# A change to a kernel

A Trainium2 kernel in raw Bass. Each change is traced through the code before it is run; then its result is given, and at the end why.

## The inputs

From the reference program:

~~~python
kernel_name = 'mk_recurrent_d1_jaxref_r8_2c53a2'
~~~

The reference program's inputs, by name, type and shape:

~~~text
L0_attn_x: float32 [1, 2048, 128]
L0_attn_Wv: float32 [128, 128]
L0_attn_Wk: float32 [128, 128]
L0_attn_Wq: float32 [128, 128]
L0_attn_Wo: float32 [128, 128]
L0_attn_bo: float32 [128]
L0_ffn_Wqkv: float32 [6, 128, 3072]
L0_ffn_q_scale: float32 [6, 64]
L0_ffn_k_scale: float32 [6, 64]
L0_ffn_Wo: float32 [6, 1024, 128]
L0_ffn_ln_g: float32 [6, 128]
L0_ffn_ln_b: float32 [6, 128]
L0_ffn_W1: float32 [6, 128, 682]
L0_ffn_b1: float32 [6, 682]
L0_ffn_W2: float32 [6, 341, 128]
L0_ffn_b2: float32 [6, 128]
~~~

## The kernel

This version passes the check below. Parts that the changes do not touch are left out, as marked.

~~~python
from contextlib import ExitStack
import numpy as np
import concourse.bass as bass
from concourse import mybir
F32 = mybir.dt.float32
F32R = mybir.dt.float32r
BF16 = mybir.dt.bfloat16
ALU = mybir.AluOpType
ACT = mybir.ActivationFunctionType
AX = mybir.AxisListType
P = 128
SEQ = 2048
DIM = 128
TILES = SEQ // P
BANK = 512
# ... lines 16 to 20 left out
RING = 3
ROUND = 4 * (4 * TILES + 2)
LEAD = 20
PSLOTS = 8
PVLAG = 2
VCOL = 32
DEPTH = 6
NH = 16
HD = 64
PAIRS = NH // 2
WIN = 32
NWIN = P // WIN
KEYS = 2 * WIN
INNER = NH * HD
FF = int(DIM * 4 * 2 / 3)
FFT = 3
FFL = FF - (FFT - 1) * P
STEPS = DEPTH * TILES
EPS = 1e-5
LAST = 5
def need(eng, sem, value):
    if not isinstance(value, int) or value > 0:
        eng.wait_ge(sem, value)
def layer_of(n):
    l = n // TILES if isinstance(n, int) else (n >> 4)
    return l if isinstance(n, int) else l.with_bounds(min_val=0, max_val=DEPTH - 1)
# ... lines 47 to 52 stand in the diff
        return persistent.enter_context(nc.sbuf_tensor(name, shape, dt))
# ... lines 54 to 60 stand in the diff
            wout = ctx.enter_context(nc.sbuf_tensor("wout", [P, DIM], F32))
# ... lines 62 to 70 stand in the diff
            return ctx.enter_context(nc.sbuf_tensor(name, shape, dt))
        def sem(name):
            return ctx.enter_context(nc.semaphore(name))
        xin = sb("xin", [P, TILES, DIM])
        xc = sb("xc", [P, TILES, DIM])
        sq = sb("sq", [P, TILES, DIM])
        mean = sb("mean", [P, TILES])
        std = sb("std", [P, TILES])
        rstd = sb("rstd", [P, TILES])
        w = sb("w_in", [P, 3, DIM])
        split = sb("split", [P, 4, SEQ], F32R)
        ps = ctx.enter_context(nc.psum_tensor("psA", [P, 8, BANK], F32))
        x_in, w_in, cst_in, stored = sem("x_in"), sem("w_in_s"), sem("cst_in"), sem("stored")
        v_sum, v_mean, v_xc, v_var, v_rstd, v_xn = (sem(f"v_{n}") for n in ("sum", "mean", "xc", "var", "rstd", "xn"))
        a_sq, p_xt, a_xt, p_qk, v_hi, v_lo, p_v, a_v = (
            sem(n) for n in ("a_sq", "p_xt", "a_xt", "p_qk", "v_hi", "v_lo", "p_v", "a_v"))
        g_zero, a_std = sem("g_zero"), sem("a_std")
        block = ctx.enter_context(nc.Block())
        @block.sync
        def _(sp):
            sp.dma_start(xin[:], x[0].rearrange("(t p) d -> p t d", p=P)).then_inc(x_in, 16)
            sp.dma_start(ident[:], eye).then_inc(cst_in, 16)
            for n, src in enumerate((wq, wk, wv)):
                sp.dma_start(w[:, n, :], src).then_inc(w_in, 16)
            sp.dma_start(wout[:], wo).then_inc(cst_in, 16)
            sp.dma_start(bout[:], bo.rearrange("(d a) -> d a", a=1)).then_inc(cst_in, 16)
            for n in range(4):
                sp.wait_ge(v_hi if n % 2 == 0 else v_lo, 4 * (n // 2 + 1))
                sp.dma_start(scratch[n], split[:, n, :].bitcast(F32)).then_inc(stored, 16)
            sp.wait_ge(stored, 64)
        @block.gpsimd
        def _(pool):
            pool.memset(X[:, 0:1], 0.0).then_inc(g_zero, 1)
# ... lines 104 to 129 left out
        def _(act):
            act.wait_ge(v_xc, 1)
            act.activation(sq[:], xc[:], ACT.Square).then_inc(a_sq, 1)
            act.wait_ge(v_rstd, 1)
            act.activation(std[:], rstd[:], ACT.Sqrt).then_inc(a_std, 1)
            for c in range(4):
                act.wait_ge(p_xt, c + 1)
                act.activation(X[:, 1 + c * BANK:1 + (c + 1) * BANK], ps[:, c, :], ACT.Copy).then_inc(a_xt, 1)
            for c in range(4):
                act.wait_ge(p_v, c + 1)
                act.activation(vtok[:, 4 * c:4 * c + 4, :], ps[:, c, :].rearrange("p (t d) -> p t d", t=4),
                               ACT.Copy).then_inc(a_v, 1)
# ... lines 142 to 178 left out
def stage_b(nc, scratch, max_scratch, ident, vtok, otok):
    WARM = 20
    TOTAL = GH * TILES
    with ExitStack() as ctx:
        def sb(name, shape, dt=F32):
            return ctx.enter_context(nc.sbuf_tensor(name, shape, dt))
        def pb(name, shape):
            return ctx.enter_context(nc.psum_tensor(name, shape, F32))
        def sem(name):
            return ctx.enter_context(nc.semaphore(name))
# ... lines 189 to 192 left out
        prob = sb("prob", [P, PSLOTS, SEQ])
        part = sb("part", [P, 2, TILES, 4])
# ... lines 195 to 207 left out
        p_exp, a_exp, p_pv, a_oacc, p_ot, v_rden = (
            sem(n) for n in ("p_exp", "a_exp", "p_pv", "a_oacc", "p_otr", "v_rdenB"))
        slots = ring_slots()
        LOADS = 9
        block = ctx.enter_context(nc.Block())
# ... lines 213 to 252 left out
        def _(pool):
            pool.memset(zero2[:].bitcast(F32), 0.0).then_inc(g_init, 1)
            pool.memset(vs[:], 0.0).then_inc(g_init, 1)
            pool.wait_ge(g_init, 2)
            pool.memset(vs[:, :, :, GD:GD + 1], 1.0).then_inc(g_init, 1)
            pool.wait_ge(g_init, 3)
            def values(h, b):
                pool.tensor_copy(vs[:, b, :, 0:GD], vtok[:, :, bass.ds(h * GD, GD)]).then_inc(g_vs, 1)
            values(0, 0)
            values(1, 1)
            with pool.Fori(1, GH // 2) as hh:
                for b in range(2):
                    pool.wait_ge(p_pv, TILES * (hh * 2 + b - 1))
                    values(hh * 2 + b, b)
# ... lines 267 to 306 left out
            def step(w, k, lead):
                if not (isinstance(w, int) and w + LEAD >= TOTAL):
                    reduce_tile(w + LEAD, k + LEAD, lead)
                if k % TILES == PVLAG and k > PVLAG:
                    finish_head(lead * 4 + (k // TILES - 1), k // TILES - 1)
                if k % TILES == MAXSTEP and k < TOTAL - TILES:
                    split_max(lead * 4 + (k // TILES + 1), k // TILES + 1)
# ... lines 314 to 317 left out
            def step(w, k, lead):
                for half in range(2):
                    act.wait_ge(p_exp, w * 2 + half + 1)
                    if k >= PSLOTS:
                        act.wait_ge(p_pv, lead * (4 * TILES) + (k - PSLOTS + 1))
                    act.activation(prob[:, k % PSLOTS, half * 2 * BANK:(half + 1) * 2 * BANK],
                                   ps_exp[:, half, :], ACT.Exp, scale=GD ** -0.5).then_inc(a_exp, 1)
                if k % TILES == 1 and k > 1:
                    save_o(lead * 4 + (k // TILES - 1), k > TILES + 1)
# ... lines 327 to 334 left out
        def _(pe):
# ... lines 336 to 386 left out
            def step(w, k, lead):
                ahead = not (isinstance(w, int) and w + LEAD >= TOTAL)
                if ahead:
                    max_scores(w + LEAD, k + LEAD, 0, lead)
                    max_scores(w + LEAD, k + LEAD, 1, lead)
                exp_scores(w, k, 0)
                exp_scores(w, k, 1)
                if ahead:
                    max_scores(w + LEAD, k + LEAD, 2, lead)
                    max_scores(w + LEAD, k + LEAD, 3, lead)
                if k >= PVLAG:
                    value_products(w, k)
                if k % TILES == PVLAG and k > PVLAG:
                    turn_o(lead * 4 + (k // TILES - 1), k // TILES - 1, lead)
                if k % TILES == MAXSTEP and k < TOTAL - TILES:
                    turn_max(lead * 4 + (k // TILES + 1), k // TILES + 1, lead)
            walk(pe, step)
# ... lines 404 to 417 stand in the diff
                last = pe.transpose(ps[:, t // 4, t % 4 * P:(t % 4 + 1) * P], otok[:, t, :], ident[:])
                if t % 4 == 3:
                    last.then_inc(p_t, 1)
            for c in range(4):
                pe.wait_ge(a_t, c + 1)
                pe.matmul(ps[:, 4 + c, :], wout[:], ot[:, c * BANK:(c + 1) * BANK],
                          start=True, stop=True).then_inc(p_w, 1)
        @block.scalar
        def _(act):
            for c in range(4):
                act.wait_ge(p_t, c + 1)
                act.activation(ot[:, c * BANK:(c + 1) * BANK], ps[:, c, :], ACT.Copy).then_inc(a_t, 1)
        @block.vector
        def _(dve):
            for c in range(4):
# ... lines 433 to 446 stand in the diff
        scales = sb("scales", [P, DEPTH, 4, HD])
        gcol = sb("gcol", [P, DEPTH])
        bcol = sb("bcol", [P, DEPTH])
        b2col = sb("b2col", [P, DEPTH])
        b1col = sb("b1col", [P, 2, FFT, DEPTH])
        rope_sb = sb("rope_sb", [P, TILES, 4, HD])
        cscale = sb("cscale", [P, 1])
        mask_f = sb("mask_f", [P, 2, KEYS])
        mask_b = sb("mask_b", [P, 2, KEYS], BF16)
        ident_b = sb("ident_b", [P, P], BF16)
        mean_w = sb("mean_w", [P, P])
# ... lines 458 to 463 stand in the diff
        rot2 = sb("rot2", [P, 2, INNER])
        rotn = sb("rotn", [P, 2, INNER])
# ... lines 466 to 479 stand in the diff
        pT = sb("pT", [P, PAIRS, P])
        on = sb("on", [P, INNER])
# ... lines 482 to 493 stand in the diff
        w_qkv, w_o, w_1, w_2, vmoved = sem("w_qkv"), sem("w_o"), sem("w_1"), sem("w_2"), sem("vmoved")
        g_memset, v_memset, v_cst = sem("g_memset"), sem("v_memset"), sem("v_cst")
# ... lines 496 to 518 stand in the diff
        def upto(value):
# ... lines 520 to 533 stand in the diff
                    sp.dma_start(wo_sb[s * HD:(s + 1) * HD], src[s]).then_inc(w_o, 16)
            def load_1(l):
                for a in range(2):
                    sp.dma_start(w1_sb[:, a, 0:FF], lw1[l, :, a * FF:(a + 1) * FF]).then_inc(w_1, 16)
            def load_2(l):
                for j in range(FFT):
                    rows = P if j < FFT - 1 else FFL
                    sp.dma_start(w2_sb[0:rows, j, :], lw2[l, j * P:j * P + rows, :]).then_inc(w_2, 16)
            def move_v(n, r, first=False):
# ... lines 543 to 549 left out
                for s in range(2):
                    half = slice(s * PAIRS * HD, (s + 1) * PAIRS * HD)
                    row = s * KEYS
                    dst = vwin[:].rearrange("p c s q d -> p c s (q d)")
                    sp.dma_start(dst[row:row + WIN, 0:1, s, :], prev[P - WIN:P, :, half]).then_inc(vmoved, 16)
                    sp.dma_start(dst[row + WIN:row + KEYS, 0:1, s, :], cur[0:WIN, :, half]).then_inc(vmoved, 16)
# ... lines 556 to 566 stand in the diff
                sp.wait_ge(p_a, l * TILES)
                load_1(l)
                move_v(l * TILES + 2, 2)
                sp.wait_ge(p_w2, l * TILES)
                load_2(l)
# ... lines 572 to 593 stand in the diff
        def _(pool):
            pool.dma_start(rope_sb[:], rope).then_inc(cst, 16)
            pool.dma_start(cscale[:], carry_scale).then_inc(cst, 16)
            pool.dma_start(mask_f[:], mask).then_inc(cst, 16)
            pool.memset(vwin[:], 0.0).then_inc(g_memset, 1)
# ... lines 599 to 601 left out
            pool.wait_ge(par, NPAR * 16)
            pool.wait_ge(v_memset, 4)
            def shift(dst, src, t, before, done, n):
                at = t * P
                pool.tensor_copy(dst[0:P // 2, :], src[0:P // 2, bass.ds(at + 1, P)])
                for s_before, value in before:
                    need(pool, s_before, value)
                pool.tensor_copy(dst[P // 2:P, :], src[P // 2:P, bass.ds(at, P)]).then_inc(done, 1)
# ... lines 610 to 622 stand in the diff
                        pool.tensor_tensor(rot[:, part], rot[:, part], rot2[:, part], ALU.add).then_inc(add, 1)
# ... lines 624 to 630 stand in the diff
                        pool.tensor_tensor(rotn[:, part].rearrange("p (h d) -> p h d", d=HD),
                                           rot[:, part].rearrange("p (h d) -> p h d", d=HD),
                                           rnorm[:, part].unsqueeze(2).broadcast_to([P, NH, HD]),
                                           ALU.mult).then_inc(mul, 1)
                if (n := on_tile(i, 3)) is not None:
# ... lines 636 to 648 stand in the diff
            dve.memset(w1_sb[:], 0.0).then_inc(v_memset, 1)
            dve.memset(w2_sb[:], 0.0).then_inc(v_memset, 1)
            dve.memset(eps[:], EPS)
            dve.memset(kT[:], 0.0).then_inc(v_memset, 1)
            dve.memset(mean_w[:], 1.0 / DIM).then_inc(v_memset, 1)
            dve.wait_ge(cst, 48)
            dve.tensor_copy(mask_b[:], mask_f[:]).then_inc(v_cst, 1)
            dve.tensor_copy(ident_b[:], ident[:]).then_inc(v_cst, 1)
            dve.wait_ge(par, NPAR * 16)
            dve.wait_ge(g_memset, 3)
            def rotate(part, ps):
# ... lines 660 to 664 left out
                for a, b in ((0, half), (half, 0)):
                    last = dve.tensor_tensor(r2[:, :, a:a + half], x3[:, :, b:b + half],
                                             tab[:, 2 * part + 1, a:a + half].unsqueeze(1)
                                             .broadcast_to([P, NH, half]), ALU.mult)
                return last
            def sum_squares(part, n, squares, s_sum):
# ... lines 671 to 688 stand in the diff
                    cols = bass.ds((n & (TILES - 1)) * P + 1, P)
                    dve.scalar_tensor_tensor(out=X[:, cols], in0=small[0][:, 0:P], scalar=b2col[:, bass.ds(l, 1)],
                                             in1=Y[:, cols], op0=ALU.add, op1=ALU.add).then_inc(v_x, 1)
                if (n := on_tile(i, 0)) is not None:
                    dve.wait_ge(a_sqk, n + 1)
                    need(dve, g_mulk, n)
                    rotate(1, big[1]).then_inc(v_k, 1)
# ... lines 696 to 702 stand in the diff
                    dve.tensor_reduce(den[:], prob[:].rearrange("p (h k) -> p h k", k=KEYS), AX.X,
# ... lines 704 to 735 stand in the diff
                    dve.wait_ge(p_pv, n + 1)
                    dve.wait_ge(v_rden, n + 1)
                    need(dve, p_ot, n)
                    dve.tensor_tensor(on[:].rearrange("p (h d) -> p h d", d=HD),
                                      big[2][:].rearrange("p (h d) -> p h d", d=HD),
                                      rden[:].unsqueeze(2).broadcast_to([P, NH, HD]), ALU.mult).then_inc(v_on, 1)
                if (n := on_tile(i, 4)) is not None:
                    l = layer_of(n)
                    dve.wait_ge(p_a, n + 1)
                    dve.wait_ge(a_gelu, n + 1)
# ... lines 746 to 755 stand in the diff
            for l in range(DEPTH):
                half = HD // 2
                for k, vec in ((0, lqs), (2, lks)):
                    row = vec[l].rearrange("(o d) -> o d", o=1)
                    act.dma_start(scales[:, l, k, :], row.broadcast_to([P, HD])).then_inc(par, 16)
# ... lines 761 to 766 left out
            for l in range(DEPTH):
                for a in range(2):
                    for j in range(FFT):
                        rows = P if j < FFT - 1 else FFL
                        src = lb1[l, a * FF + j * P:a * FF + j * P + rows].rearrange("(d o) -> d o", o=1)
# ... lines 772 to 785 stand in the diff
                    act.activation(sq[:, 0], big[0][:], ACT.Square).then_inc(a_sqq, 1)
                if (n := on_tile(i, 3)) is not None:
                    act.wait_ge(p_ot, n + 1)
                    need(act, p_wo, n)
                    copy(oT[:].rearrange("p q t -> p (q t)"), big[2][:]).then_inc(a_oT, 1)
                if (n := on_tile(i, 0)) is not None:
                    act.wait_ge(p_k, n + 1)
                    need(act, v_ssk, n)
                    act.activation(sq[:, 1], big[1][:], ACT.Square).then_inc(a_sqk, 1)
                if (n := on_tile(i, 1)) is not None:
                    act.wait_ge(p_tk, n + 1)
                    act.wait_ge(a_carry, n + 1)
                    for s in range(2):
                        rows = slice(s * HD, (s + 1) * HD)
                        last = copy(kT[rows, :, s, WIN:WIN + P], big[2][rows].rearrange("p (q t) -> p q t", t=P))
                    last.then_inc(a_kT, 1)
                if (n := on_tile(i, 2)) is not None:
                    act.wait_ge(p_pt, n + 1)
                    need(act, p_pv, n)
                    copy(pT[:].rearrange("p q t -> p (q t)"), big[0][:]).then_inc(a_pT, 1)
                if (n := on_tile(i, 0)) is not None:
                    act.wait_ge(p_v, n + 1)
                    need(act, vmoved, (n - 2) * (NVM * 16))
                    copy(vtile[:, bass.ds(n & 3, 1), :].rearrange("p o d -> p (o d)"), big[2][:]).then_inc(a_v, 1)
                if (n := on_tile(i, 1)) is not None:
# ... lines 811 to 836 stand in the diff
            pe.wait_ge(v_cst, 2)
            def turn(ps, src):
                for p in range(PAIRS):
# ... lines 840 to 870 stand in the diff
                    turn(big[2], rotn[:, 1]).then_inc(p_tk, 1)
                if (n := on_tile(i, 5)) is not None:
# ... lines 873 to 879 stand in the diff
                    pe.wait_ge(a_exp, n + 1)
# ... lines 881 to 886 stand in the diff
                if (n := on_tile(i, 1)) is not None:
                    need(pe, v_q, upto(i + 1))
                    need(pe, a_pT, i - 1)
                    turn(big[0], rotn[:, 0]).then_inc(p_tq, 1)
                if (n := on_tile(i, 3)) is not None:
                    pe.wait_ge(a_oT, n + 1)
                    pe.wait_ge(w_o, (layer_of(n) + 1) * (NO * 16))
                    need(pe, v_x, n - 1)
                    for p in range(PAIRS):
                        last = pe.matmul(small[0][:, 0:P], wo_sb[:, p, :], oT[:, p, :],
# ... lines 897 to 917 left out
                if (n := on_tile(i, 2)) is not None:
# ... lines 919 to 923 left out
                    for p in range(PAIRS):
                        for c in range(NWIN):
                            rows = slice(c * WIN, (c + 1) * WIN)
                            last = pe.matmul(big[2][rows, p * P:(p + 1) * P], pT[:, p, rows], vwin[:, c, :, p, :],
                                             start=True, stop=True, skip_group_check=True)
                    last.then_inc(p_pv, 1)
                if (n := on_tile(i, 4)) is not None:
                    pe.wait_ge(v_yn, n + 1)
                    pe.wait_ge(w_1, (layer_of(n) + 1) * (N1 * 16))
                    need(pe, v_y, upto(i - 2))
                    for ps, a, done in ((small[1], 1, p_gate), (small[0], 0, p_a)):
                        for j in range(FFT):
                            last = pe.matmul(ps[:, j * P:(j + 1) * P], w1_sb[:, a, j * P:(j + 1) * P], yn[:],
# ... lines 937 to 947 stand in the diff
        ps = ctx.enter_context(nc.psum_tensor("psE", [P, 4, BANK], F32))
        x_in, stored, a_g, v_z, p_z, v_res = (sem(n) for n in ("x_inE", "storedE", "a_g", "v_z", "p_z", "v_res"))
# ... lines 950 to 955 stand in the diff
                sp.wait_ge(v_res, c + 1)
                sp.dma_start(rows[:, 4 * c:4 * c + 4], res[:, 4 * c:4 * c + 4]).then_inc(stored, 16)
            sp.wait_ge(stored, 64)
        @block.scalar
        def _(act):
            for c in range(4):
                act.activation(g[:, c * BANK:(c + 1) * BANK], X[:, 1 + c * BANK:1 + (c + 1) * BANK],
# ... lines 963 to 969 stand in the diff
                dve.tensor_tensor(z[:, cols], att[:, cols], g[:, cols], ALU.mult).then_inc(v_z, 1)
            for c in range(4):
                dve.wait_ge(p_z, c + 1)
                dve.tensor_tensor(res[:, 4 * c:4 * c + 4], ps[:, c, :].rearrange("p (t d) -> p t d", t=4),
                                  xin[:, 4 * c:4 * c + 4], ALU.add).then_inc(v_res, 1)
        @block.tensor
        def _(pe):
            for t in range(TILES):
                if t % 4 == 0:
                    pe.wait_ge(v_z, t // 4 + 1)
                last = pe.transpose(ps[:, t // 4, t % 4 * P:(t % 4 + 1) * P], z[:, t * P:(t + 1) * P], ident[:])
                if t % 4 == 3:
                    last.then_inc(p_z, 1)
# ... lines 983 to 991 left out
    scale = base[None, :] ** power[:, None]
# ... lines 993 to 996 left out
    carry = np.tile(base ** (P / (WIN // 2)), 2).reshape(P, 1).astype(f)
# ... lines 998 to 1019 left out
~~~

## The check

Each version is built for the chip and then run in the instruction-level simulator with its race detector on. The run must end, and the outputs must be finite and agree with the reference within bounds. A version can fail by a data race, a semaphore race, a deadlock, NaN or inf, wrong values, a read of memory that it has not written, or a refusal by the build. The simulator fills memory that was never written with NaN and refuses most reads of bytes that still belong to an earlier tile. The race detector takes semaphore waits and drains, with what follows from them, as order. Queue order serves between TensorE's matmuls and transposes, except in the row-tile case below; on another engine it does not order a compute instruction's write after an earlier compute instruction's read, whatever the distance. It also counts as data races, when nothing orders them, two engines on one PSUM bank and 32-partition quadrant, reads included; two matmuls from different row tiles of one tiling mode into one bank and quadrant; and two Pool instructions in which different Q7 cores both read or both write the same 16 partitions, the cores being counted from each operand's start partition. A wait on an engine's compute instruction covers its earlier compute instructions. Most reads of SBUF or PSUM bytes last written under another tensor's name are refused, padding included.

## Change 1, to the kernel above

~~~diff
--- before.py
+++ after.py
@@ -47,6 +47,7 @@
 def build(nc, x, wv, wk, wq, wo, bo, lqkv, lqs, lks, lwo, lg, lb, lw1, lb1, lw2, lb2,
           rope, carry_scale, mask, eye, out):
     scratch = nc.dram_tensor("split_operands", [4, DIM, SEQ], F32, kind="Internal").ap()
+    att_scratch = nc.dram_tensor("attention", [P, SEQ], F32, kind="Internal").ap()
     max_scratch = nc.dram_tensor("maxima", [2, TILES, P], F32, kind="Internal").ap()
     persistent = ExitStack()
     def keep(name, shape, dt=F32):
@@ -54,7 +55,6 @@
     with persistent:
         ident = keep("ident", [P, P])
         X = keep("X", [P, 1 + SEQ])
-        att = keep("att", [P, SEQ])
         with ExitStack() as ctx:
             vtok = ctx.enter_context(nc.sbuf_tensor("vtok", [P, TILES, DIM], F32))
             otok = ctx.enter_context(nc.sbuf_tensor("otok", [P, TILES, DIM], F32))
@@ -62,9 +62,9 @@
             bout = ctx.enter_context(nc.sbuf_tensor("bout", [P, 1], F32))
             stage_a(nc, x, wq, wk, wv, wo, bo, eye, scratch, ident, X, vtok, wout, bout)
             stage_b(nc, scratch, max_scratch, ident, vtok, otok)
-            stage_c(nc, ident, otok, wout, bout, att)
+            stage_c(nc, ident, otok, wout, bout, att_scratch)
         stage_d(nc, lqkv, lqs, lks, lwo, lg, lb, lw1, lb1, lw2, lb2, rope, carry_scale, mask, ident, X)
-        stage_e(nc, x, ident, X, att, out)
+        stage_e(nc, x, ident, X, att_scratch, out)
 def stage_a(nc, x, wq, wk, wv, wo, bo, eye, scratch, ident, X, vtok, wout, bout):
     with ExitStack() as ctx:
         def sb(name, shape, dt=F32):
@@ -404,14 +404,22 @@
             for w in range(TOTAL, TOTAL + PVLAG):
                 value_products(w, w)
             turn_o(GH - 1, GH - 1, 0)
-def stage_c(nc, ident, otok, wout, bout, att):
+def stage_c(nc, ident, otok, wout, bout, att_scratch):
     with ExitStack() as ctx:
         def sem(name):
             return ctx.enter_context(nc.semaphore(name))
         ot = ctx.enter_context(nc.sbuf_tensor("ot", [P, SEQ], F32))
+        att = ctx.enter_context(nc.sbuf_tensor("att", [P, SEQ], F32))
         ps = ctx.enter_context(nc.psum_tensor("psC", [P, 8, BANK], F32))
-        p_t, a_t, p_w, v_w = sem("p_t"), sem("a_t"), sem("p_w"), sem("v_w")
+        p_t, a_t, p_w, v_w, stored = sem("p_t"), sem("a_t"), sem("p_w"), sem("v_w"), sem("storedC")
         block = ctx.enter_context(nc.Block())
+        @block.sync
+        def _(sp):
+            for c in range(4):
+                cols = slice(c * BANK, (c + 1) * BANK)
+                sp.wait_ge(v_w, c + 1)
+                sp.dma_start(att_scratch[:, cols], att[:, cols]).then_inc(stored, 16)
+            sp.wait_ge(stored, 64)
         @block.tensor
         def _(pe):
             for t in range(TILES):
@@ -433,14 +441,15 @@
                 dve.wait_ge(p_w, c + 1)
                 dve.tensor_scalar(att[:, c * BANK:(c + 1) * BANK], ps[:, 4 + c, :], bout[:, 0:1], None,
                                   ALU.add).then_inc(v_w, 1)
-            dve.wait_ge(v_w, 4)
 def stage_d(nc, lqkv, lqs, lks, lwo, lg, lb, lw1, lb1, lw2, lb2, rope, carry_scale, mask, ident, X):
     with ExitStack() as ctx:
         def sb(name, shape, dt=F32):
             return ctx.enter_context(nc.sbuf_tensor(name, shape, dt))
         def sem(name):
             return ctx.enter_context(nc.semaphore(name))
-        wqkv = sb("wqkv", [P, 2, 3 * INNER])
+        w_hi = sb("w_hi", [P, 2, 3 * INNER], F32R)
+        w_lo = sb("w_lo", [P, 2, 3 * INNER], F32R)
+        w_new = sb("w_new", [P, 4, 3, HD])
         wo_sb = sb("wo_sb", [P, PAIRS, DIM])
         w1_sb = sb("w1_sb", [P, 2, FFT * P])
         w2_sb = sb("w2_sb", [P, FFT, DIM])
@@ -458,6 +467,8 @@
         eps = sb("eps", [P, 1])
         Y = sb("Y", [P, 1 + SEQ])
         xs = sb("xs", [P, P])
+        xs_hi = sb("xs_hi", [P, P], F32R)
+        xs_lo = sb("xs_lo", [P, P], F32R)
         ys = sb("ys", [P, P])
         tab = sb("tab", [P, 4, HD])
         rot = sb("rot", [P, 2, INNER])
@@ -466,14 +477,13 @@
         sq = sb("sqD", [P, 2, INNER])
         ssum = sb("ssum", [P, 2, NH])
         clamped = sb("clamped", [P, 2, NH])
-        norm = sb("norm", [P, 2, NH])
+        lognorm = sb("lognorm", [P, 2, NH])
         rnorm = sb("rnorm", [P, 2, NH])
         qT = sb("qT", [P, PAIRS, P])
         kT = sb("kT", [P, PAIRS, 2, WIN + P])
         vtile = sb("vtile", [P, 4, INNER])
         vwin = sb("vwin", [P, NWIN, 2, PAIRS, HD])
         mx = sb("mx", [P, NH])
-        shifted = sb("shifted", [P, NH * KEYS])
         prob = sb("probD", [P, NH * KEYS])
         den = sb("den", [P, NH])
         rden = sb("rdenD", [P, NH])
@@ -482,12 +492,10 @@
         oT = sb("oT", [P, PAIRS, P])
         yc = sb("yc", [P, P])
         ysq = sb("ysq", [P, P])
-        std = sb("stdD", [P, P])
+        logvar = sb("logvar", [P, P])
         rstd = sb("rstdD", [P, P])
-        yn0 = sb("yn0", [P, P])
         yn = sb("yn", [P, P])
         gate = sb("gate", [P, FFT, P])
-        hid = sb("hid", [P, FFT, P])
         big = [ctx.enter_context(nc.psum_tensor(f"big{n}", [P, 2 * BANK], F32)) for n in range(3)]
         small = [ctx.enter_context(nc.psum_tensor(f"small{n}", [P, BANK], F32)) for n in range(2)]
         par, cst = sem("par"), sem("cst")
@@ -496,23 +504,27 @@
         (p_tq, p_tk, p_ot, p_q, p_mu, p_k, p_wo, p_v, p_var, p_pt, p_gate, p_a, p_s, p_pv, p_w2) = (
             sem(f"p_{n}") for n in ("tq", "tk", "otD", "q", "mu", "k", "wo", "vD", "var", "pt", "gate", "a", "s",
                                     "pvD", "w2"))
-        (a_carry, a_qT, a_kT, a_oT, a_sqq, a_sqk, a_v, a_norm, a_std, a_pT, a_gelu, a_exp) = (
-            sem(f"a_{n}") for n in ("carry", "qT", "kT", "oT", "sqq", "sqk", "vD", "norm", "stdD", "pT", "gelu", "expD"))
-        (v_q, v_yc, v_ysq, v_ssq, v_k, v_ssk, v_clamp, v_rk, v_y, v_rstd, v_yn0, v_yn, v_hid, v_max, v_sub,
+        (a_carry, a_qT, a_kT, a_oT, a_sqq, a_sqk, a_v, a_lnn, a_lnv, a_rnorm, a_rstd, a_pT, a_gelu, a_exp) = (
+            sem(f"a_{n}") for n in ("carry", "qT", "kT", "oT", "sqq", "sqk", "vD", "lnn", "lnv", "rnorm", "rstdD", "pT", "gelu", "expD"))
+        (v_q, v_yc, v_ysq, v_ssq, v_k, v_ssk, v_clamp, v_y, v_xhi, v_whi, v_yn0, v_yn, v_hid, v_max, v_sub,
          v_on, v_den, v_rden, v_x) = (
-            sem(f"v_{n}") for n in ("q", "yc", "ysq", "ssq", "k", "ssk", "clamp", "rk", "y", "rstdD", "yn0",
+            sem(f"v_{n}") for n in ("q", "yc", "ysq", "ssq", "k", "ssk", "clamp", "y", "xhi", "whi", "yn0",
                                     "yn", "hid", "max", "sub", "on", "den", "rdenD", "x"))
-        (g_addq, g_mulq, g_addk, g_mulk, g_xs, g_tab, g_ys) = (
-            sem(f"g_{n}") for n in ("addq", "mulq", "addk", "mulk", "xs", "tab", "ys"))
+        (g_addq, g_mulq, g_addk, g_mulk, g_xs, g_xlo, g_wlo, g_tab, g_ys) = (
+            sem(f"g_{n}") for n in ("addq", "mulq", "addk", "mulk", "xs", "xlo", "wlo", "tab", "ys"))
         block = ctx.enter_context(nc.Block())
-        NPAR, NQKV, NO, N1, N2, NVM = 15 * DEPTH, 5, 2, 2, FFT, 10
+        NPAR, NFIRST, NSHARE, NO, N1, N2, NVM = 15 * DEPTH, 5, 2, 2, 2, FFT, 10
         def pipeline(eng, step):
             for i in range(LAST):
                 step(i)
-            with eng.Fori(LAST, STEPS) as i:
-                step(i)
+            for ends in ((LAST, STEPS - TILES), (STEPS - TILES, STEPS)):
+                with eng.Fori(*ends) as i:
+                    step(i, ends[1] < STEPS)
             for i in range(STEPS, STEPS + LAST):
-                step(i)
+                step(i, False)
+        def share(w, l, t):
+            w = w[:, bass.ds(l & 1, 1), :].rearrange("f o (a t d) -> f (o a) t d", a=3, d=HD)
+            return w[:, :, bass.ds(t, 1), :].rearrange("f a o d -> f a (o d)")
         def on_tile(i, lag):
             n = i - lag
             return None if isinstance(n, int) and not 0 <= n < STEPS else n
@@ -520,14 +532,13 @@
             return min(value, STEPS) if isinstance(value, int) else value
         @block.sync
         def _(sp):
-            def load_qkv(l):
-                whole = wqkv[:, bass.ds(l & 1, 1), :].rearrange("f o d -> f (o d)")
+            def load_first():
                 for part in range(2):
-                    src = lqkv[l, :, part * INNER:(part + 1) * INNER].rearrange("f (s p d) -> f s p d", s=2, d=HD)
-                    dst = whole[:, part * INNER:(part + 1) * INNER].rearrange("f (p s d) -> f s p d", s=2, d=HD)
+                    src = lqkv[0, :, part * INNER:(part + 1) * INNER].rearrange("f (s p d) -> f s p d", s=2, d=HD)
+                    dst = rot[:, part].rearrange("f (p s d) -> f s p d", s=2, d=HD)
                     for s in range(2):
                         sp.dma_start(dst[:, s], src[:, s]).then_inc(w_qkv, 16)
-                sp.dma_start(whole[:, 2 * INNER:], lqkv[l, :, 2 * INNER:]).then_inc(w_qkv, 16)
+                sp.dma_start(rotn[:, 0], lqkv[0, :, 2 * INNER:]).then_inc(w_qkv, 16)
             def load_o(l):
                 src = lwo[l].rearrange("(s p d) n -> s d p n", s=2, d=HD)
                 for s in range(2):
@@ -556,11 +567,9 @@
                     for c in range(1, NWIN):
                         sp.dma_start(dst[row:row + KEYS, c:c + 1, s, :],
                                      cur[WIN * (c - 1):WIN * (c + 1), :, half]).then_inc(vmoved, 16)
-            def layer(l, more):
+            def layer(l):
                 for t in (-1, 0):
                     move_v(l * TILES + t, t & 3)
-                if more:
-                    load_qkv(l + 1)
                 sp.wait_ge(p_wo, l * TILES)
                 load_o(l)
                 move_v(l * TILES + 1, 1)
@@ -572,22 +581,19 @@
                 with sp.Fori(0, 3) as g:
                     for t in range(3, 7):
                         move_v(l * TILES + g * 4 + t, t & 3)
-            load_qkv(0)
+            load_first()
             load_o(0)
             sp.wait_ge(v_memset, 4)
             load_1(0)
             load_2(0)
-            sp.wait_ge(w_qkv, NQKV * 16)
-            load_qkv(1)
             move_v(0, 0, first=True)
             for t in (1, 2):
-                move_v(t, t)
+                move_v(t, t & 3)
             with sp.Fori(0, 3) as g:
                 for t in range(3, 7):
                     move_v(g * 4 + t, t & 3)
-            with sp.Fori(1, DEPTH - 1) as l:
-                layer(l, True)
-            layer(DEPTH - 1, False)
+            with sp.Fori(1, DEPTH) as l:
+                layer(l)
             move_v(STEPS - 1, 3)
             sp.wait_ge(vmoved, NVM * 16 * STEPS)
         @block.gpsimd
@@ -610,13 +616,16 @@
                 pool.wait_ge(done, n + 1)
             def prepare(n, before):
                 t, l = n & (TILES - 1), layer_of(n)
-                need(pool, p_v, n)
+                need(pool, g_xlo, n)
                 shift(xs, X, t, before, g_xs, n)
                 need(pool, v_k, n)
                 src = rope_sb[:, bass.ds(t, 1), :, :].rearrange("p o k d -> p (o k) d")
                 fac = scales[:, bass.ds(l, 1), :, :].rearrange("p o k d -> p (o k) d")
                 pool.tensor_tensor(tab[:], src, fac, ALU.mult).then_inc(g_tab, 1)
-            def step(i):
+                pool.wait_ge(v_xhi, n + 1)
+                need(pool, p_v, n)
+                pool.tensor_tensor(xs_lo[:], xs[:], xs_hi[:].bitcast(F32), ALU.subtract).then_inc(g_xlo, 1)
+            def step(i, split=True):
                 if (n := on_tile(i, 0)) is not None:
                     for part, (done, add) in enumerate(((v_q, g_addq), (v_k, g_addk))):
                         pool.wait_ge(done, n + 1)
@@ -624,7 +633,7 @@
                 if (n := on_tile(i, -1)) is not None:
                     prepare(n, [(g_addk, n)])
                 if (n := on_tile(i, 0)) is not None:
-                    pool.wait_ge(v_rk, n + 1)
+                    pool.wait_ge(a_rnorm, n + 1)
                     for part, (add, turned, mul) in enumerate(((g_addq, p_tq, g_mulq), (g_addk, p_tk, g_mulk))):
                         pool.wait_ge(add, n + 1)
                         need(pool, turned, n)
@@ -636,13 +645,25 @@
                     pool.wait_ge(v_y, n + 1)
                     need(pool, v_yc, n)
                     shift(ys, Y, n & (TILES - 1), [(g_mulk, upto(i + 1))], g_ys, n)
+                if split and (n := on_tile(i, 0)) is not None:
+                    pool.wait_ge(v_whi, TILES + n + 1)
+                    l, t = layer_of(n) + 1, n & (TILES - 1)
+                    pool.tensor_tensor(share(w_lo, l, t), w_new[:, bass.ds(n & 3, 1)].rearrange("f o a d -> f (o a) d"),
+                                       share(w_hi, l, t).bitcast(F32), ALU.subtract).then_inc(g_wlo, 1)
             prepare(0, [(g_memset, 3)])
+            pool.wait_ge(v_whi, TILES)
+            pool.tensor_tensor(w_lo[:, 0, 0:2 * INNER], rot[:].rearrange("p a d -> p (a d)"),
+                               w_hi[:, 0, 0:2 * INNER].bitcast(F32), ALU.subtract)
+            pool.tensor_tensor(w_lo[:, 0, 2 * INNER:], rotn[:, 0], w_hi[:, 0, 2 * INNER:].bitcast(F32),
+                               ALU.subtract).then_inc(g_wlo, TILES)
             for i in range(LAST):
                 step(i)
-            with pool.Fori(LAST, STEPS - 1) as i:
+            with pool.Fori(LAST, STEPS - TILES) as i:
                 step(i)
+            with pool.Fori(STEPS - TILES, STEPS - 1) as i:
+                step(i, False)
             for i in range(STEPS - 1, STEPS + LAST):
-                step(i)
+                step(i, False)
         @block.vector
         def _(dve):
             dve.memset(b1col[:], 0.0).then_inc(v_memset, 1)
@@ -671,18 +692,26 @@
                 dve.wait_ge(squares, n + 1)
                 dve.tensor_reduce(ssum[:, part], sq[:, part].rearrange("p (h d) -> p h d", d=HD), AX.X,
                                   ALU.add).then_inc(s_sum, 1)
-            def step(i):
-                if (n := on_tile(i, 4)) is not None:
-                    dve.wait_ge(p_mu, n + 1)
-                    dve.tensor_tensor(yc[:], small[1][:, 0:P], ys[:], ALU.subtract).then_inc(v_yc, 1)
-                    dve.wait_ge(v_yc, n + 1)
-                    need(dve, p_var, n)
-                    dve.tensor_tensor(ysq[:], yc[:], yc[:], ALU.mult).then_inc(v_ysq, 1)
+            def split_x(n):
+                dve.wait_ge(g_xs, n + 1)
+                need(dve, p_v, n)
+                dve.tensor_copy(xs_hi[:], xs[:]).then_inc(v_xhi, 1)
+            dve.wait_ge(w_qkv, NFIRST * 16)
+            dve.tensor_copy(w_hi[:, 0, 0:2 * INNER], rot[:].rearrange("p a d -> p (a d)"))
+            dve.tensor_copy(w_hi[:, 0, 2 * INNER:], rotn[:, 0]).then_inc(v_whi, TILES)
+            split_x(0)
+            def step(i, split=True):
                 if (n := on_tile(i, 0)) is not None:
                     dve.wait_ge(a_sqq, n + 1)
                     dve.wait_ge(g_tab, n + 1)
                     need(dve, g_mulq, n)
                     rotate(0, big[0]).then_inc(v_q, 1)
+                if (n := on_tile(i, 4)) is not None:
+                    dve.wait_ge(p_mu, n + 1)
+                    dve.tensor_tensor(yc[:], ys[:], small[1][:, 0:P], ALU.subtract).then_inc(v_yc, 1)
+                    dve.wait_ge(v_yc, n + 1)
+                    need(dve, p_var, n)
+                    dve.tensor_tensor(ysq[:], yc[:], yc[:], ALU.mult).then_inc(v_ysq, 1)
                 if (n := on_tile(i, 5)) is not None:
                     l = layer_of(n)
                     dve.wait_ge(p_w2, n + 1)
@@ -696,7 +725,7 @@
                     sum_squares(0, n, a_sqq, v_ssq)
                     sum_squares(1, n, a_sqk, v_ssk)
                     dve.wait_ge(v_ssk, n + 1)
-                    need(dve, a_norm, n)
+                    need(dve, a_lnn, n)
                     dve.tensor_scalar(clamped[:], ssum[:], 1e-24, None, ALU.max).then_inc(v_clamp, 1)
                 if (n := on_tile(i, 2)) is not None:
                     dve.wait_ge(a_exp, n + 1)
@@ -704,32 +733,32 @@
                                       ALU.add).then_inc(v_den, 1)
                     dve.wait_ge(v_den, n + 1)
                     dve.reciprocal(rden[:], den[:]).then_inc(v_rden, 1)
+                if split and (n := on_tile(i, 0)) is not None:
+                    l, t = layer_of(n) + 1, n & (TILES - 1)
+                    dve.wait_ge(w_qkv, (n + 1) * (NSHARE * 16) + NFIRST * 16)
+                    dve.tensor_copy(share(w_hi, l, t), w_new[:, bass.ds(n & 3, 1)].rearrange(
+                        "f o a d -> f (o a) d")).then_inc(v_whi, 1)
                 if (n := on_tile(i, 3)) is not None:
                     dve.wait_ge(p_wo, n + 1)
                     cols = bass.ds((n & (TILES - 1)) * P + 1, P)
                     dve.tensor_tensor(Y[:, cols], small[0][:, 0:P], X[:, cols], ALU.add).then_inc(v_y, 1)
-                if (n := on_tile(i, 0)) is not None:
-                    dve.wait_ge(a_norm, n + 1)
-                    need(dve, g_mulk, n)
-                    dve.reciprocal(rnorm[:], norm[:]).then_inc(v_rk, 1)
+                if (n := on_tile(i, -1)) is not None:
+                    split_x(n)
                 if (n := on_tile(i, 4)) is not None:
                     l = layer_of(n)
-                    dve.wait_ge(a_std, n + 1)
-                    dve.reciprocal(rstd[:], std[:]).then_inc(v_rstd, 1)
-                    dve.wait_ge(v_rstd, n + 1)
-                    dve.scalar_tensor_tensor(out=yn0[:], in0=yc[:], scalar=-1.0, in1=rstd[:], op0=ALU.mult,
-                                             op1=ALU.mult).then_inc(v_yn0, 1)
+                    dve.wait_ge(a_rstd, n + 1)
+                    dve.tensor_tensor(ysq[:], yc[:], rstd[:], ALU.mult).then_inc(v_yn0, 1)
                     dve.wait_ge(v_yn0, n + 1)
                     need(dve, p_a, n)
-                    dve.tensor_scalar(yn[:], yn0[:], gcol[:, bass.ds(l, 1)], bcol[:, bass.ds(l, 1)], ALU.mult,
+                    dve.tensor_scalar(yn[:], ysq[:], gcol[:, bass.ds(l, 1)], bcol[:, bass.ds(l, 1)], ALU.mult,
                                       ALU.add).then_inc(v_yn, 1)
                 if (n := on_tile(i, 1)) is not None:
                     s3 = big[1][:].rearrange("p (h k) -> p h k", k=KEYS)
                     dve.wait_ge(p_s, n + 1)
                     dve.tensor_reduce(mx[:], s3, AX.X, ALU.max).then_inc(v_max, 1)
                     dve.wait_ge(v_max, n + 1)
-                    need(dve, a_exp, n)
-                    dve.tensor_tensor(shifted[:].rearrange("p (h k) -> p h k", k=KEYS), s3,
+                    need(dve, p_pt, n)
+                    dve.tensor_tensor(prob[:].rearrange("p (h k) -> p h k", k=KEYS), s3,
                                       mx[:].unsqueeze(2).broadcast_to([P, NH, KEYS]), ALU.subtract)\
                        .then_inc(v_sub, 1)
                 if (n := on_tile(i, 2)) is not None:
@@ -746,10 +775,17 @@
                     need(dve, p_w2, n)
                     for j in range(FFT):
                         last = dve.scalar_tensor_tensor(
-                            out=hid[:, j, :], in0=small[0][:, j * P:(j + 1) * P],
+                            out=gate[:, j, :], in0=small[0][:, j * P:(j + 1) * P],
                             scalar=b1col[:, 0, j, bass.ds(l, 1)], in1=gate[:, j, :], op0=ALU.add, op1=ALU.mult)
                     last.then_inc(v_hid, 1)
-            pipeline(dve, step)
+            for i in range(LAST):
+                step(i)
+            with dve.Fori(LAST, STEPS - TILES) as i:
+                step(i)
+            with dve.Fori(STEPS - TILES, STEPS - 1) as i:
+                step(i, False)
+            for i in range(STEPS - 1, STEPS + LAST):
+                step(i, False)
             dve.wait_ge(v_x, STEPS)
         @block.scalar
         def _(act):
@@ -772,14 +808,22 @@
                         act.dma_start(b1col[0:rows, a, j, l:l + 1], src).then_inc(par, 16)
             act.wait_ge(par, NPAR * 16)
             act.wait_ge(cst, 48)
+            def load_share(c):
+                l, t, r = (c >> 4) + 1, c & (TILES - 1), c & 3
+                head = (t >> 1) + (t & 1) * PAIRS
+                if not isinstance(c, int):
+                    l = l.with_bounds(min_val=1, max_val=DEPTH - 1)
+                    head = head.with_bounds(min_val=0, max_val=NH - 1)
+                heads = lqkv[bass.ds(l, 1)].rearrange("o f (a h d) -> (o f) a h d", a=3, d=HD)
+                for at, parts in ((head, slice(0, 2)), (t, slice(2, 3))):
+                    dst = w_new[:, bass.ds(r, 1), parts].rearrange("f o a d -> f (o a) d")
+                    src = heads[:, parts, bass.ds(at, 1), :].rearrange("f a o d -> f a (o d)")
+                    act.dma_start(dst, src).then_inc(w_qkv, 16)
+            act.wait_ge(w_qkv, NFIRST * 16)
+            load_share(0)
             def copy(dst, src):
                 return act.activation(dst, src, ACT.Copy)
-            def step(i):
-                if (n := on_tile(i, 1)) is not None:
-                    need(act, p_s, n)
-                    need(act, a_kT, n)
-                    act.activation(kT[:, :, :, 0:WIN], kT[:, :, :, P:P + WIN], ACT.Copy,
-                                   scale=cscale[:, 0:1]).then_inc(a_carry, 1)
+            def step(i, split=True):
                 if (n := on_tile(i, 0)) is not None:
                     act.wait_ge(p_q, n + 1)
                     need(act, v_ssq, n)
@@ -811,26 +855,48 @@
                     act.wait_ge(p_tq, n + 1)
                     copy(qT[:].rearrange("p q t -> p (q t)"), big[0][:]).then_inc(a_qT, 1)
                 if (n := on_tile(i, 0)) is not None:
+                    act.preload_act_table_set("natural_log_exp_and_others")
                     act.wait_ge(v_clamp, n + 1)
-                    need(act, v_rk, n)
-                    act.activation(norm[:], clamped[:], ACT.Sqrt).then_inc(a_norm, 1)
+                    act.activation(lognorm[:], clamped[:], ACT.Ln).then_inc(a_lnn, 1)
                 if (n := on_tile(i, 4)) is not None:
                     act.wait_ge(p_var, n + 1)
-                    need(act, v_rstd, n)
-                    act.activation(std[:], small[1][:, 0:P], ACT.Sqrt, bias=eps[:, 0:1]).then_inc(a_std, 1)
+                    act.activation(logvar[:], small[1][:, 0:P], ACT.Ln, bias=eps[:, 0:1]).then_inc(a_lnv, 1)
+                if (n := on_tile(i, 0)) is not None:
+                    act.wait_ge(a_lnn, n + 1)
+                    need(act, g_mulk, n)
+                    act.activation(rnorm[:], lognorm[:], ACT.Exp, scale=-0.5).then_inc(a_rnorm, 1)
+                if (n := on_tile(i, 4)) is not None:
+                    act.wait_ge(a_lnv, n + 1)
+                    need(act, v_yn0, n)
+                    act.activation(rstd[:], logvar[:], ACT.Exp, scale=-0.5).then_inc(a_rstd, 1)
+                if (n := on_tile(i, 0)) is not None:
+                    need(act, p_s, n)
+                    need(act, a_kT, n)
+                    act.activation(kT[:, :, :, 0:WIN], kT[:, :, :, P:P + WIN], ACT.Copy,
+                                   scale=cscale[:, 0:1]).then_inc(a_carry, 1)
+                if split and (n := on_tile(i, -1)) is not None:
+                    need(act, v_whi, TILES + n)
+                    load_share(n)
                 if (n := on_tile(i, 1)) is not None:
                     act.wait_ge(v_sub, n + 1)
-                    need(act, p_pt, n)
-                    need(act, v_den, n)
-                    act.activation(prob[:], shifted[:], ACT.Exp).then_inc(a_exp, 1)
+                    act.activation(prob[:], prob[:], ACT.Exp).then_inc(a_exp, 1)
                 if (n := on_tile(i, 4)) is not None:
                     act.wait_ge(p_gate, n + 1)
-                    need(act, v_hid, n)
+                    need(act, p_w2, n)
                     for j in range(FFT):
                         last = act.activation(gate[:, j, :], small[1][:, j * P:(j + 1) * P], ACT.Gelu,
                                               bias=b1col[:, 1, j, bass.ds(layer_of(n), 1)])
                     last.then_inc(a_gelu, 1)
-            pipeline(act, step)
+            for i in range(LAST):
+                step(i)
+            with act.Fori(LAST, STEPS - TILES - 1) as i:
+                step(i)
+            for i in (STEPS - TILES - 1,):
+                step(i, False)
+            with act.Fori(STEPS - TILES, STEPS) as i:
+                step(i, False)
+            for i in range(STEPS, STEPS + LAST):
+                step(i, False)
         @block.tensor
         def _(pe):
             pe.wait_ge(v_memset, 5)
@@ -840,31 +906,29 @@
                     last = pe.transpose(ps[:, p * P:(p + 1) * P], src[:, p * P:(p + 1) * P], ident[:])
                 return last
             def project(ps, part, l):
-                w = wqkv[:, bass.ds(l & 1, 1), :].rearrange("f o d -> f (o d)")
+                hi, lo = (w[:, bass.ds(l & 1, 1), :].rearrange("f o d -> f (o d)") for w in (w_hi, w_lo))
                 for h in range(2):
                     at = part * INNER + h * BANK
-                    last = pe.matmul(ps[:, h * BANK:(h + 1) * BANK], xs[:], w[:, at:at + BANK],
-                                     start=True, stop=True)
+                    for k, (a, b) in enumerate(((xs_hi, hi), (xs_hi, lo), (xs_lo, hi))):
+                        last = pe.matmul(ps[:, h * BANK:(h + 1) * BANK], a[:], b[:, at:at + BANK],
+                                         start=(k == 0), stop=(k == 2))
                 return last
-            def step(i):
-                if (n := on_tile(i, 0)) is not None:
-                    pe.wait_ge(g_xs, n + 1)
-                    pe.wait_ge(w_qkv, (layer_of(n) + 1) * (NQKV * 16))
+            def step(i, split=True):
+                if (n := on_tile(i, 0)) is not None:
+                    pe.wait_ge(g_xlo, n + 1)
+                    pe.wait_ge(g_wlo, (layer_of(n) + 1) * TILES)
                     need(pe, a_qT, n - 1)
                     project(big[0], 0, layer_of(n)).then_inc(p_q, 1)
                 if (n := on_tile(i, 3)) is not None:
                     pe.wait_ge(v_on, n + 1)
                     turn(big[2], on).then_inc(p_ot, 1)
+                if (n := on_tile(i, 0)) is not None:
+                    need(pe, v_sub, n - 1)
+                    project(big[1], 1, layer_of(n)).then_inc(p_k, 1)
                 if (n := on_tile(i, 4)) is not None:
                     pe.wait_ge(g_ys, n + 1)
                     need(pe, a_gelu, n)
                     pe.matmul(small[1][:, 0:P], mean_w[:], ys[:], start=True, stop=True).then_inc(p_mu, 1)
-                if (n := on_tile(i, 0)) is not None:
-                    need(pe, v_sub, n - 1)
-                    project(big[1], 1, layer_of(n)).then_inc(p_k, 1)
-                if (n := on_tile(i, 4)) is not None:
-                    pe.wait_ge(v_ysq, n + 1)
-                    pe.matmul(small[1][:, 0:P], mean_w[:], ysq[:], start=True, stop=True).then_inc(p_var, 1)
                 if (n := on_tile(i, 1)) is not None:
                     pe.wait_ge(g_mulk, n + 1)
                     need(pe, a_oT, i - 2)
@@ -873,7 +937,7 @@
                     pe.wait_ge(v_hid, n + 1)
                     pe.wait_ge(w_2, (layer_of(n) + 1) * (N2 * 16))
                     for j in range(FFT):
-                        last = pe.matmul(small[0][:, 0:P], w2_sb[:, j, :], hid[:, j, :],
+                        last = pe.matmul(small[0][:, 0:P], w2_sb[:, j, :], gate[:, j, :],
                                          start=(j == 0), stop=(j == FFT - 1))
                     last.then_inc(p_w2, 1)
                 if (n := on_tile(i, 2)) is not None:
@@ -881,6 +945,9 @@
                     pe.wait_ge(v_q, upto(i + 1))
                     need(pe, a_qT, upto(i - 1))
                     turn(big[0], prob).then_inc(p_pt, 1)
+                if (n := on_tile(i, 4)) is not None:
+                    pe.wait_ge(v_ysq, n + 1)
+                    pe.matmul(small[1][:, 0:P], mean_w[:], ysq[:], start=True, stop=True).then_inc(p_var, 1)
                 if (n := on_tile(i, 0)) is not None:
                     need(pe, a_kT, i)
                     project(big[2], 2, layer_of(n)).then_inc(p_v, 1)
@@ -937,11 +1004,12 @@
                                              start=True, stop=True)
                         last.then_inc(done, 1)
             pipeline(pe, step)
-def stage_e(nc, x, ident, X, att, out):
+def stage_e(nc, x, ident, X, att_scratch, out):
     with ExitStack() as ctx:
         def sem(name):
             return ctx.enter_context(nc.semaphore(name))
         xin = ctx.enter_context(nc.sbuf_tensor("xinE", [P, TILES, DIM], F32))
+        att = ctx.enter_context(nc.sbuf_tensor("attE", [P, SEQ], F32))
         g = ctx.enter_context(nc.sbuf_tensor("gE", [P, SEQ], F32))
         z = ctx.enter_context(nc.sbuf_tensor("zE", [P, SEQ], F32))
         res = ctx.enter_context(nc.sbuf_tensor("resE", [P, TILES, DIM], F32))
@@ -950,6 +1018,7 @@
         block = ctx.enter_context(nc.Block())
         @block.sync
         def _(sp):
+            sp.dma_start(att[:], att_scratch).then_inc(x_in, 16)
             sp.dma_start(xin[:], x[0].rearrange("(t p) d -> p t d", p=P)).then_inc(x_in, 16)
             rows = out[0].rearrange("(t p) d -> p t d", p=P)
             for c in range(4):
@@ -963,7 +1032,7 @@
                                ACT.Silu).then_inc(a_g, 1)
         @block.vector
         def _(dve):
-            dve.wait_ge(x_in, 16)
+            dve.wait_ge(x_in, 32)
             for c in range(4):
                 cols = slice(c * BANK, (c + 1) * BANK)
                 dve.wait_ge(a_g, c + 1)
~~~

### Trace

1. Hunks in order.
- build, stage_c, stage_e: `att` leaves persistent SBUF and passes through DRAM `att_scratch`; new `storedC`; the `x_in` wait goes to 32.
- Stage D buffers: `wqkv` becomes `w_hi`, `w_lo` (F32R) and `w_new` (4 slots). `xs_hi` and `xs_lo` are added. `shifted`, `hid`, `yn0` go, and `prob`, `gate`, `ysq` are reused in place.
- Semaphores: `v_xhi`, `v_whi`, `g_xlo`, `g_wlo`, `a_lnn`, `a_lnv`, `a_rnorm`, `a_rstd`.
- Loops split at 80 (79 on act). `share` is added.
- sp: `load_first` into `rot` and `rotn`; one `layer` loop.
- pool: low parts. dve: `split_x`, share copy, reordering. act: `load_share`, Ln/Exp, `a_carry` moved to lag 0. pe: three-term `project`, mu and var moved.

2. Attention spill. sp waits `v_w` c+1, stores, then `sp.wait_ge(stored, 64)`; the last `v_w` is covered although dve's wait went. Stage E issues two loads on `x_in`, 32 in all, and dve waits 32. Each block ends before the next starts. Closed.

3. Space in stage D, KiB per partition: ident and X 8.5; w_hi and w_lo 48; w_new 3; wo/w1/w2 8.5; scales 6; rope 16; masks, ident_b, mean_w 1.5; Y 8; xs, xs_hi, xs_lo, ys 2; tab 1; rot, rot2, rotn, sq 32; qT 4; kT 10; vtile and vwin 32; prob, pT, on, oT 16; five LN tiles 2.5; gate 1.5; small ones about 1. The total is near 202, against about 208. It fits with more than 5 KiB left.

4. Constants: seven names, seven values, `15 * DEPTH, 5, 2, 2, 2, FFT, 10`: NFIRST=5, NSHARE=2, NO=2, N1=2, N2=3, NVM=10. Correct.

5. Loop counts. dve runs 0..4, 5..79, 80..94 without split, 95..100; its `split_x` tiles are 0 plus 1..95, and at i=95 n=96 gives None. dve and pool shares are n=0..79. act loads 0 up front, then n=i+1 for i=0..78, so 1..79; step 79 has split off. `g_wlo` ends at 16+80=96, and tile 95 waits (5+1)*16=96. Match.

6. Layout. Position t in the q/k part is (p, s) with p=t>>1, s=t&1; the source head is s*8+p, and the code has `(t >> 1) + (t & 1) * PAIRS`. The V part uses t. `share` gives [128,3,64], as does `w_new[:, slot]`. Head bounds 0..15 and layer 1..5 hold.

7. Can the `w_qkv` counts be met by wrong DMAs? The first five give 80, and act waits 80 before `load_share(0)`. Share n+1 is issued only after `v_whi` reaches TILES+n+1, which follows dve's wait for (n+1)*32+80. Only one share is in flight, so every wait for a share asks for everything issued. The Trainium skill (DMA page) warns about two transfers sharing a semaphore; here both of a pair are waited for in full.

8. `w_new` slot reuse. Load n overwrites share n-4. The high copy of n-4 is behind `v_whi` TILES+n. For the pool read: before share n-1 dve waited `g_tab` n, given in prepare(n-1) at pool step n-2, after share n-3. That covers n-4.

9. Are weights overwritten while read? Share 16 (layer 2, buffer 0) is copied in dve step 16 after `a_sqq` 17, from `p_q` 17, which follows tile 15's V projection on the PE queue. Pool's low part follows `v_whi`. pe waits `g_wlo` 32 for tile 16: pool step 15 ends with it and depends on nothing of PE step 16. Closed.

10. Staging in `rot` and `rotn`. dve and pool both read them first. dve's `rotate(0,...)` waits `a_sqq` 1, from `p_q` 1, from `g_wlo` 16, from `v_whi` 16. All reads precede the first overwrite. Pool's own write to `rotn` follows `v_q` 1, same chain. Both `w_lo` halves are written before the increment.

11. `xs`. prepare(n) waits `g_xlo` n, which followed `v_xhi` n, so both readers of the old `xs` are done. `xs_hi` and `xs_lo` are written after `p_v` n. Could the lost early `p_v` expose X? Tile n-16 of X is written at dve step n-11, and pool's earlier `v_k` waits cover it.

12. Deadlock in step i? pool prepare(i+1) waits `v_xhi` i+2. dve gives it after `p_v` i+1 and `p_wo` i-2. pe reaches V after `a_exp` of tile i-2 (act step i-1), `v_ysq` of tile i-4 (early in dve step i) and `a_kT` of tile i-1. `p_wo` needs `a_oT`, early in act step i. None needs pool's multiply of tile i. dve's share i needs a load from act step i-1, itself waiting share i-1. No cycle among printed lines.

13. LN chain. `yc` is now ys minus mean and the factor -1 is gone: same sign. var moves after mu on `small[1]`; it waits `v_ysq`, after dve's read, and act's Ln waits `p_var`, so the bank is never shared at once. `ysq` is overwritten after `a_rstd`, hence after PE read it; the next tile's write follows a wait on the new `v_yc`, covering dve's older reads. `logvar` rewrite: `p_var` leads back to dve's earlier `a_rstd` wait.

14. Norm. exp(-0.5 ln s) at 1e-24 is 1e12, finite. `lognorm` is rewritten after `v_clamp` n+1; before it dve waited `g_mulk` n, which followed `a_rnorm` n. `rnorm` waits `g_mulk` n. Ln, Exp, Gelu sit in sets that the added preload and the builder switch; the Trainium skill's ScalarE page puts ln and exp together in `natural_log_exp_and_others`.

15. `prob` in place. sub at tile n waits `p_pt` n (PE) and own `v_max` n+1, covering the `den` read. Exp waits `v_sub`, and `den` and turn wait `a_exp`. The `mx` rewrite follows `a_exp` of the earlier tile. `gate`: gelu waits `p_w2` n, from `v_hid` n; closed too.

16. `a_carry` at lag 0. Tile n=i copies after `a_kT` i (tile i-1's keys, same act step) and `p_s` i. The scores need `a_qT` and `a_kT`, given earlier in that act step; their exact lines are left out. kT at lag 1 waits `a_carry` from the previous step. For n=0 it reads zeros, ordered by `p_q` through pe's `v_memset` wait. Same recurrence as before.

17. `project`: three F32R products per bank, start on the first, each h its own bank. Operands are written as F32R by dve and pool. Increments of TILES by a compute instruction remain unusual: the Trainium skill's overview names 1 for compute semaphores, and no printed line shows the builder's view. The preload call has the same standing.

18. Weighing. No fault was found. The riskiest access is act's DMA into `w_new` slot n&3, closed by `need(act, v_whi, TILES + n)` with dve's `g_tab` wait. The remaining risk is builder refusal or a left-out line. The forecast is a pass.

Verdict before the run: it passes the check (chance of passing: 77 in 100).

### Result

The version passed the check.

## Why change 1 passed

A near version failed with a semaphore race:

~~~text
SemaphoreRace: Activation (I-8966) increments semaphore 147:w_qkv from 112 to 128 and is not ordered after DVE (I-8262)'s wait for it >= 112, which can be met by Activation (I-8952) (incremented it to 96), Activation (I-8953) (incremented it to 112) and also by Activation (I-8953) (incremented it to 112) and this update: on hardware the wait may pass after either.
~~~

From that version to this one:

~~~diff
--- before.py
+++ after.py
@@ -876,4 +876,5 @@
                                    scale=cscale[:, 0:1]).then_inc(a_carry, 1)
                 if split and (n := on_tile(i, -1)) is not None:
+                    need(act, v_whi, TILES + n)
                     load_share(n)
                 if (n := on_tile(i, 1)) is not None:
~~~

The easiest place to break is the per-tile weight load on `w_qkv`. DVE waits for `(n + 1) * (NSHARE * 16) + NFIRST * 16`, which is 112 for share 0: 80 from the first five DMAs plus 32 from the pair of share 0. The count proves that both DMAs landed only if nothing issued later can contribute to it.

`need(act, v_whi, TILES + n)` before `load_share(n)` ensures this. For n=1 it asks for 17. DVE produces 17 only with the copy of share 0, and that copy follows its wait for 112. So one share is in flight at a time.

The near version lacks this line. In step 0 ACT needs only `v_clamp` and other events that come before DVE's share wait. Its next DMA, likely the first of share 1, is then unordered with that wait. The message says so: I-8966 takes `w_qkv` from 112 to 128, and the wait can be met by I-8953 and this update instead of by I-8952 and I-8953.

The deciding rule comes from the message. The Trainium skill's DMA page supports it: with two DMAs in flight on one semaphore, a wait can pass before the earlier one has fully landed. The same line, with DVE's `g_tab` wait, also orders the reuse of the four slots of `w_new`.

The trace in hindsight. The forecast was right. Step 7 decided it: it took n=0, found 80 before `load_share(0)`, and showed that share n+1 waits for `v_whi` at TILES+n+1, so each wait for a share on `w_qkv` asks for everything issued. Step 8 closed the slot reuse, and step 18 named the very line that the near version lacks. The pass settles for the build and the simulator the doubts of step 17, the increment by `TILES` on a compute instruction and the preload call, but nothing about the chip. Step 16 rested partly on the left-out score lines, and step 12 covered only the printed ones.

To carry over. When a change streams loads in small groups on one counting semaphore, check that each group is issued only after the consumer's wait for the previous group has passed, or after the increments which that wait counts. Enough buffer slots for the data do not make the count unambiguous.
